# A change to a kernel

A Trainium2 kernel in raw Bass. Each change is traced through the code before it is run; then its result is given, and at the end why.

## The inputs

From the reference program:

~~~python
kernel_name = 'mk_seq_preln_d1_jaxref_r8_f59ed2'
_drawn_inputs = setup_inputs
def setup_inputs(seed: int=0):
    np.random.seed(seed)
    _w = jnp.asarray
    def _L0_attn_setup():
        import jax, jax.numpy as jnp
        import numpy as np
        NUM_HEADS = 16
        def _stablemax3_s(x):
            pos = 1.0 + x * (1.0 + 0.5 * x * (1.0 + x / 3.0))
            neg = 1.0 / (1.0 - x * (1.0 - 0.5 * x * (1.0 - x / 3.0)))
            return jnp.where(x >= 0, pos, neg)
        def stablemax3(logits, axis=-1):
            logits = logits - jnp.max(logits, axis=axis, keepdims=True)
            s = _stablemax3_s(logits)
            return s / jnp.sum(s, axis=axis, keepdims=True)
        key = jax.random.key(seed)
        k1, k2, k3 = jax.random.split(key, 3)
        B, S, D = (2, 256, 128)
        x = jax.random.normal(k1, (B, S, D), dtype=jnp.float32)
        w_qkv = jax.random.normal(k2, (3 * D, D), dtype=jnp.float32) * 0.02
        w_out = jax.random.normal(k3, (D, D), dtype=jnp.float32) * 0.02
        b_out = jnp.zeros((D,), dtype=jnp.float32)
        return {'x': x, 'w_qkv': w_qkv, 'w_out': w_out, 'b_out': b_out}
    _L0_attn_in = _L0_attn_setup()
    def _L0_ffn_setup():
        import jax, jax.numpy as jnp
        import numpy as np
        B, S, D, F, E, K = (4, 256, 128, 512, 4, 2)
        key = jax.random.key(seed)
        k = jax.random.split(key, 6)
        x = jax.random.normal(k[0], (B, S, D), jnp.float32)
        router_w = jax.random.normal(k[1], (D, E), jnp.float32) * D ** (-0.5)
        router_b = jnp.zeros((E,), jnp.float32)
        w1 = jax.random.normal(k[2], (E, D, F), jnp.float32) * 0.02
        w3 = jax.random.normal(k[3], (E, D, F), jnp.float32) * 0.02
        w2 = jax.random.normal(k[4], (E, F, D), jnp.float32) * 0.02
        return {'x': x, 'router_w': router_w, 'router_b': router_b, 'w1': w1, 'w3': w3, 'w2': w2}
    _L0_ffn_in = _L0_ffn_setup()
    _d = {'L0_attn_x': _L0_attn_in['x'], 'L0_attn_w_qkv': _L0_attn_in['w_qkv'], 'L0_attn_w_out': _L0_attn_in['w_out'], 'L0_attn_b_out': _L0_attn_in['b_out'], 'L0_ffn_router_w': _L0_ffn_in['router_w'], 'L0_ffn_router_b': _L0_ffn_in['router_b'], 'L0_ffn_w1': _L0_ffn_in['w1'], 'L0_ffn_w3': _L0_ffn_in['w3'], 'L0_ffn_w2': _L0_ffn_in['w2']}
    _x0 = _d['L0_attn_x']
    _d['L0_attn_x'] = jax.random.normal(jax.random.fold_in(jax.random.key(seed), 1), (32, 256, 128), dtype=_x0.dtype)
    del _x0
    return _d
def setup_inputs(seed=0):
    import zlib
    import numpy as np
    out = dict(_drawn_inputs(seed))
    spreads = {'L0_attn_b_out': (0.0, 0.1), 'L0_ffn_router_b': (0.0, 0.8)}
    factors = {'L0_attn_w_qkv': 8.0,
     'L0_attn_w_out': 8.0,
     'L0_ffn_router_w': 8.0,
     'L0_ffn_w1': 6.373,
     'L0_ffn_w3': 6.343,
     'L0_ffn_w2': 6.352}
    for name, (base, spread) in spreads.items():
        noise = np.random.default_rng([zlib.crc32(name.encode()), seed]).standard_normal(out[name].shape)
        drawn = base * np.exp(spread * noise) if base else spread * noise
        out[name] = jnp.asarray(drawn.astype(out[name].dtype))
    for name, factor in factors.items():
        out[name] = (out[name] * factor).astype(out[name].dtype)
    return out
~~~

## The kernel

This version passes the check below. Parts that the changes do not touch are left out, as marked.

~~~python
import concourse.bass as bass
from concourse import mybir
from contextlib import ExitStack
def attention_then_experts_kernel(nc: bass.Bass, x: bass.AP, w_qkv: bass.AP, w_out: bass.AP, b_out: bass.AP,
                                  router_w: bass.AP, router_b: bass.AP, w1: bass.AP, w3: bass.AP, w2: bass.AP,
                                  out: bass.AP):
    F32 = mybir.dt.float32
    F32R = mybir.dt.float32r
    ALU = mybir.AluOpType
    ACT = mybir.ActivationFunctionType
    AX = mybir.AxisListType
    B, S, D = x.shape
    E, _, F = w1.shape
    H = 16
# ... lines 15 to 17 left out
    C = S // 128
    G = H // 4
    FB = F // 128
    NB = E * FB
    U = G * C
    TILE = 32
    TERMS = 4
    HALF = 32
    MROW = 2 * HALF
    ROWS = MROW + 2
    GP = H // 2
# ... lines 29 to 34 left out
    with ctx:
        def sb(name, shape, dt=F32):
            return ctx.enter_context(nc.sbuf_tensor(name, shape, dt))
        def sem(name):
            return ctx.enter_context(nc.semaphore(name))
        ident = sb("ident", [128, 128])
# ... lines 41 to 56 left out
        qk = sb("qk", [128, 2 * S])
        qk_split = sb("qk_split", [128, 2, 2, S], F32R)
        q_tile = sb("q_tile", [128, G, S], F32R)
        k_tile = sb("k_tile", [128, G, S], F32R)
        k_stack = [sb(f"k_stack{i}", [128, GP, S], F32R) for i in range(2)]
        q_pad = [sb(f"q_pad{i}", [128, GP, 2, S], F32R) for i in range(2)]
        v_pad = [sb(f"v_pad{i}", [128, C, H, 48]) for i in range(2)]
        mx = sb("mx", [128, H, C])
        m_split = sb("m_split", [64, 128], F32R)
# ... lines 66 to 77 left out
        mean_var = sb("mean_var", [128, 2 * C, 2])
        eps_all = sb("eps_all", [128, 2 * C])
# ... lines 80 to 83 left out
        ln_var = sb("ln_var", [128, 2 * C])
        rstd0 = sb("rstd0", [128, 2 * C])
# ... lines 86 to 105 left out
        sc = ctx.enter_context(nc.psum_tensor("sc", [128, 2, 4 * S], F32))
        banks = ctx.enter_context(nc.psum_tensor("banks", [128, 3, 2 * S], F32))
        up_b, up_a = banks[:, 0, :], banks[:, 1, :]
        pv = banks[:, 2, :].rearrange("p (a t) -> p a t", a=2)
        spare = banks[:, 1:3, :].rearrange("p a t -> p (a t)")
        router_out = up_b[:, C * D:C * D + C * E].rearrange("p (c e) -> p c e", c=C)
        misc = ctx.enter_context(nc.psum_tensor("misc", [128, 512], F32))
        late_sets = ((up_a, up_b), (sc[:, 0, 0:2 * S], sc[:, 0, 2 * S:4 * S]), (sc[:, 1, 0:2 * S], sc[:, 1, 2 * S:4 * S]))
        late_router = banks[:, 2, C * D:C * D + C * E].rearrange("p (c e) -> p c e", c=C)
        b_bank = [banks[:, 2, :] if u in (3, 5, 7) else up_b for u in range(UP)]
        score_buf = [(sc[:, 0, :], sc[:, 1, :], spare)[u % 3] for u in range(U)]
        def qk_out_of(m):
# ... lines 118 to 125 stand in the diff
        ld_w1 = sem("ld_w1")
        ld_w3 = sem("ld_w3")
        ld_experts = sem("ld_experts")
# ... lines 129 to 131 left out
        blank = [sem(f"blank{i}") for i in range(2)]
# ... lines 133 to 139 left out
        agg_ok = sem("agg_ok")
        var_ok = sem("var_ok")
        lnv_ok = sem("lnv_ok")
        rstd0_ok = sem("rstd0_ok")
        newton_step = sem("newton_step")
        rstd_ok = sem("rstd_ok")
# ... lines 146 to 152 left out
        qk_full = sem("qk_full")
        qk_out = sem("qk_out")
        qk_hi_ok = sem("qk_hi_ok")
        qk_ok = sem("qk_ok")
        v_full = sem("v_full")
        v_ok = sem("v_ok")
        qk_stored = sem("qk_stored")
        stacked = [sem(f"stacked{i}") for i in range(2)]
# ... lines 161 to 166 stand in the diff
        first_tiled = [sem(f"first_tiled{i}") for i in range(2)]
        m_stacked = [sem(f"m_stacked{i}") for i in range(2)]
        w_full = sem("w_full")
# ... lines 170 to 206 left out
        STORED = 16 * 3
        TILED = 16 * 2
        FIRST_TILED = 16 * 2 * TERMS
        STACKED = 16 * 3
# ... lines 211 to 214 left out
        def has(i, off):
            return not isinstance(i, int) or 0 <= no(i, off) < B
        def after(eng, s, count):
            if not isinstance(count, int) or count > 0:
                eng.wait_ge(s, count)
# ... lines 220 to 244 left out
        def blank_stacks(eng, par):
            if par == 0:
                eng.wait_ge(xn_ok, 1)
            eng.memset(k_stack[par][:].bitcast(F32), 1.0).then_inc(blank[par], 1)
            eng.memset(q_pad[par][:].bitcast(F32), 0.0).then_inc(blank[par], 1)
        def tile_group(tile, r, g):
            return tile[r::TERMS, g, :].bitcast(F32)
        def group_part(part, g):
            return qk_split[TILE * g:TILE * (g + 1), part % 2, part // 2, :].bitcast(F32)
        def store_queries(eng):
            for k in range(2):
                eng.dma_start(scratch[0][:, 2 * k:2 * k + 2, :],
                              qk_split[:, 0, k, :].unsqueeze(1).to_broadcast([128, 2, S]).bitcast(F32)).then_inc(qk_stored, 16)
        def store_keys(eng):
            both = qk_split[:, 1, :, :].rearrange("p a t -> p (a t)")
            eng.dma_start(scratch[1].rearrange("e (u a) t -> e u (a t)", u=2),
                          both.unsqueeze(1).to_broadcast([128, 2, 2 * S]).bitcast(F32)).then_inc(qk_stored, 16)
        def tile_part(of):
            return scratch[of].rearrange("(g e) r t -> (e r) g t", g=G)
# ... lines 264 to 267 left out
        def load_stack(eng, par):
            eng.dma_start(k_stack[par][0:MROW, :, :].bitcast(F32), stack_part()).then_inc(stacked[par], 16)
        def load_pad(eng, par):
            for j in range(2):
                eng.dma_start(q_pad[par][HALF * j:HALF * (j + 1), :, j, :].bitcast(F32),
                              pad_part(j)).then_inc(stacked[par], 16)
        block = ctx.enter_context(nc.Block())
        @block.sync
        def _(sp):
# ... lines 277 to 293 left out
            def first_half(i, off):
# ... lines 295 to 304 left out
                if has(i, off + 1):
# ... lines 306 to 308 left out
                    if isinstance(i, int) and n == 0:
                        sp.wait_ge(first_tiled[1], TILED)
                    store_keys(sp)
                    if isinstance(i, int) and n == -1:
                        for r, part in enumerate((1, 3, 1, 3)):
                            sp.dma_start(tile_group(k_tile, r, 0), group_part(part, 0)).then_inc(first_tiled[0], 16)
# ... lines 315 to 321 left out
                if has(i, off + 1):
                    sp.wait_ge(qk_stored, stored_qk)
                    after(sp, s_full, scored)
                    if isinstance(i, int) and n == -1:
                        sp.dma_start(k_tile[:, 1:G, :].bitcast(F32), tile_part(1)[:, 1:G, :]).then_inc(first_tiled[1], 16)
                    else:
                        sp.dma_start(k_tile[:].bitcast(F32), tile_part(1)).then_inc(tiled, 16)
                        sp.dma_start(q_tile[:].bitcast(F32), tile_part(0)).then_inc(tiled, 16)
                    after(sp, w_full, w_used)
                    if isinstance(i, int) and 0 <= n + 1 < 2:
                        sp.wait_ge(blank[par], 2)
                    if not (isinstance(i, int) and n == -1):
                        load_stack(sp, par)
                    load_pad(sp, par)
                if isinstance(i, int) and n == 1:
                    sp.dma_start(w2_sb[:], w2.rearrange("e (c p) d -> p (e c) d", p=128)).then_inc(ld_experts, 16)
# ... lines 338 to 343 stand in the diff
                added, out_at = value(n - 1), address((n - 2) * S * D)
                gates_at, gates_read = value(GATE * n), value(16 * (n - 1))
                xn_used, x_from = value(n + 3), address((n + 3) * S * D)
                if has(i, off + 3):
                    sp.wait_ge(xn_ok, xn_used)
# ... lines 349 to 357 stand in the diff
                    sp.dma_start(batch_at(out, out_at), y_acc[par][:]).then_inc(stored[par], 16)
                if has(i, off - 1) and not (isinstance(i, int) and n == B - 1):
                    par = (off - 1) % 2
# ... lines 361 to 372 left out
        def _(pool):
            nc.gpsimd.memset(ident[:], 0.0).then_inc(consts_ok, 1)
# ... lines 375 to 391 left out
            def low_weights(k, lo, hi):
                pool.wait_ge(w_hi_ok, k + 1)
                nc.gpsimd.tensor_tensor(lo[:].rearrange("p e f -> p (e f)"),
                                        hid[:, NB // 2 * k:NB // 2 * (k + 1), :].rearrange("p n t -> p (n t)"),
                                        hi[:].rearrange("p e f -> p (e f)").bitcast(F32),
                                        ALU.subtract).then_inc(split_ok, 1)
            def first_half(i, off):
                if has(i, off + 1) and not (isinstance(i, int) and no(i, off) == -1):
                    m = no(i, off) + 1
                    pool.wait_ge(qk_out, m)
                    after(pool, qk_stored, STORED * m)
                    if isinstance(i, int) and m == 1:
                        pool.wait_ge(first_tiled[0], FIRST_TILED)
                    whole = qk[:].rearrange("p (s t) -> p s t", s=2)
                    nc.gpsimd.tensor_tensor(qk_split[:, :, 0, :], whole, zero[:].unsqueeze(2).to_broadcast([128, 2, S]),
                                            ALU.add).then_inc(qk_hi_ok, 1)
                    pool.wait_ge(qk_hi_ok, m + 1)
                    nc.gpsimd.tensor_tensor(qk_split[:, :, 1, :], whole, qk_split[:, :, 0, :].bitcast(F32),
                                            ALU.subtract).then_inc(qk_ok, 1)
                if isinstance(i, int) and no(i, off) == 0:
                    low_weights(0, w1_lo, w1_hi)
                if isinstance(i, int) and no(i, off) == 1:
                    low_weights(1, w3_lo, w3_hi)
                    pool.wait_ge(proj_ok, 4)
                    nc.gpsimd.tensor_tensor(proj_hi[:].rearrange("p s d -> p (s d)"),
                                            proj_T[:, 0:2, :].rearrange("p s d -> p (s d)"),
                                            zero[:].to_broadcast([128, 2 * D]), ALU.add).then_inc(proj_split_ok, 1)
                    pool.wait_ge(proj_split_ok, 1)
                    nc.gpsimd.tensor_tensor(proj_lo[:].rearrange("p s d -> p (s d)"),
                                            proj_T[:, 0:2, :].rearrange("p s d -> p (s d)"),
                                            proj_hi[:].rearrange("p s d -> p (s d)").bitcast(F32),
                                            ALU.subtract).then_inc(proj_split_ok, 1)
# ... lines 424 to 428 left out
            def second_half(i, off):
                lo, hi = (0 if has(i, off - 1) else C), (2 * C if has(i, off + 2) else C)
                if lo < hi:
# ... lines 432 to 436 left out
                    pool.wait_ge(agg_ok, k + 1)
                    nc.gpsimd.tensor_tensor(var_eps[:, s], mean_var[:, s, 1], eps_all[:, s], ALU.add).then_inc(var_ok, 1)
# ... lines 439 to 441 left out
                    pool.wait_ge(rstd0_ok, k + 1)
                    nc.gpsimd.tensor_tensor(newton[:, s], rstd0[:, s], rstd0[:, s], ALU.mult).then_inc(newton_step, 1)
# ... lines 444 to 453 left out
                    nc.gpsimd.tensor_tensor(rstd[:, s], rstd0[:, s], newton[:, s], ALU.mult).then_inc(rstd_ok, 1)
# ... lines 455 to 466 left out
                if has(i, off - 1):
# ... lines 468 to 470 left out
                    nc.gpsimd.tensor_tensor(xn2_hi[:], xn2_T[:], zero[:].to_broadcast([128, S]),
                                            ALU.add).then_inc(xn2_hi_ok, 1)
                    pool.wait_ge(xn2_hi_ok, m + 1)
                    nc.gpsimd.tensor_tensor(xn2_lo[:], xn2_T[:], xn2_hi[:].bitcast(F32),
                                            ALU.subtract).then_inc(xn2_lo_ok, 1)
                    if settled(no(i, off)) and has(i, off + 2):
# ... lines 477 to 479 left out
                        nc.gpsimd.tensor_tensor(xn_split[:, 0, :], xn_T[:], zero[:].to_broadcast([128, S]),
                                                ALU.add).then_inc(xn_hi_ok, 1)
                        pool.wait_ge(xn_hi_ok, n - 1)
                        nc.gpsimd.tensor_tensor(xn_split[:, 1, :], xn_T[:], xn_split[:, 0, :].bitcast(F32),
                                                ALU.subtract).then_inc(xn_lo_ok, 1)
# ... lines 485 to 488 left out
                    nc.gpsimd.tensor_tensor(above[:].rearrange("p c i j -> p (c i j)"),
                                            above[:].rearrange("p c i j -> p (c i j)"),
                                            equal[:].rearrange("p c i j -> p (c i j)"),
                                            ALU.add).then_inc(rank_step, 1)
                    j, step = E // 2, 2
                    while j:
                        pool.wait_ge(rank_step, RANK * m + step)
                        dst = above[:, :, :, 0:j] if j > 1 else rank[:].unsqueeze(3)
                        nc.gpsimd.tensor_tensor(dst, above[:, :, :, 0:j], above[:, :, :, j:2 * j],
                                                ALU.add).then_inc(rank_step, 1)
# ... lines 499 to 501 left out
                if has(i, off):
# ... lines 503 to 505 left out
                    nc.gpsimd.tensor_tensor(x_resb[:], x_res[:], b_out_all[:].unsqueeze(1).to_broadcast([128, C, D]),
                                            ALU.add).then_inc(xres_ok, 1)
            def drain():
                m, k, s = B - 1, B + 2, slice(0, C)
                pool.wait_ge(agg_ok, k + 1)
                nc.gpsimd.tensor_tensor(var_eps[:, s], mean_var[:, s, 1], eps_all[:, s], ALU.add).then_inc(var_ok, 1)
                pool.wait_ge(var_ok, k + 1)
                nc.gpsimd.tensor_tensor(half_var[:, s], var_eps[:, s], minus_half[:, s], ALU.mult).then_inc(newton_step, 1)
                pool.wait_ge(rstd0_ok, k + 1)
                nc.gpsimd.tensor_tensor(newton[:, s], rstd0[:, s], rstd0[:, s], ALU.mult).then_inc(newton_step, 1)
# ... lines 516 to 518 left out
                nc.gpsimd.tensor_tensor(newton[:, s], newton[:, s], three_halves[:, s], ALU.add).then_inc(newton_step, 1)
                pool.wait_ge(newton_step, 4 * k + 4)
                nc.gpsimd.tensor_tensor(rstd[:, s], rstd0[:, s], newton[:, s], ALU.mult).then_inc(rstd_ok, 1)
# ... lines 522 to 526 left out
                nc.gpsimd.tensor_tensor(above[:].rearrange("p c i j -> p (c i j)"),
                                        above[:].rearrange("p c i j -> p (c i j)"),
                                        equal[:].rearrange("p c i j -> p (c i j)"), ALU.add).then_inc(rank_step, 1)
                j, step = E // 2, 2
                while j:
                    pool.wait_ge(rank_step, RANK * m + step)
                    dst = above[:, :, :, 0:j] if j > 1 else rank[:].unsqueeze(3)
                    nc.gpsimd.tensor_tensor(dst, above[:, :, :, 0:j], above[:, :, :, j:2 * j],
                                            ALU.add).then_inc(rank_step, 1)
                    j, step = j // 2, step + 1
            over_batches(pool, first_half, second_half)
# ... lines 538 to 543 stand in the diff
                    act.preload_act_table_set("silu_and_others")
                def square(u):
                    if not has(i, off):
                        return
                    k = U * n + u
# ... lines 549 to 552 left out
                def silu(u):
                    if not has(i, off - 2):
                        return
                    k = UP * (n - 2) + u
# ... lines 557 to 572 stand in the diff
                        act.wait_ge(consts_v, 3 + 2 * par)
                    act.wait_ge(v_full, m + 1)
# ... lines 575 to 580 stand in the diff
                    nc.scalar.copy(o_T[:], pv).then_inc(o_ok, 1)
                def attention_T_copied():
                    m = n - 1
                    act.wait_ge(attnT_full, m + 1)
                    after(act, res_full, m)
                    nc.scalar.copy(attn_T[:], misc[:, 0:S]).then_inc(attnT_ok, 1)
# ... lines 587 to 589 left out
                if settled(n):
                    if has(i, off + 1):
                        values_copied()
                    silu(1)
                    values_T_copied()
                    square(2)
                    silu(2)
                    square(3)
                    silu(3)
                    square(4)
                    silu(4)
                    square(5)
                    silu(5)
                    square(6)
                    attention_T_copied()
                    silu(6)
                    square(7)
                    silu(7)
                    return
                if early:
# ... lines 610 to 616 stand in the diff
                silu(1)
                if not early:
                    square(2)
                silu(2)
                if not early:
                    square(3)
                silu(3)
                if not early:
                    square(4)
                silu(4)
# ... lines 627 to 631 left out
                silu(5)
# ... lines 633 to 637 left out
            def second_half(i, off):
# ... lines 639 to 641 left out
                def high_weights(k, hi):
                    nc.scalar.copy(hi[:].rearrange("p e f -> p (e f)"),
                                   hid[:, NB // 2 * k:NB // 2 * (k + 1), :].rearrange("p n t -> p (n t)")
                                   ).then_inc(w_hi_ok, 1)
                def log_of(g):
                    act.wait_ge(poly_ok, U * n + C * (g + 1))
                    nc.scalar.activation(poly[:, C * g:C * (g + 1), :], poly[:, C * g:C * (g + 1), :], ACT.Ln,
                                         bias=2.0).then_inc(ln_ok, 1)
                def weights_of(g):
                    act.wait_ge(ln_ok, G * n + g + 1)
                    nc.scalar.activation(poly[:, C * g:C * (g + 1), :], poly[:, C * g:C * (g + 1), :], ACT.Exp,
                                         scale=-1.0).then_inc(p_ok, 1)
                if has(i, off):
                    log_of(0)
# ... lines 656 to 669 stand in the diff
                    nc.scalar.dma_start(hid[:, NB // 2:NB, :].rearrange("p (e k) t -> p e (k t)", e=E),
                                        w3.rearrange("e d f -> d e f")).then_inc(ld_w3, 16)
                if isinstance(i, int) and n == -1:
                    act.wait_ge(ld_w1, 16)
# ... lines 674 to 679 stand in the diff
                    log_of(2)
                    weights_of(0)
                    weights_of(1)
# ... lines 683 to 685 left out
                for g in range(G):
                    if settled(n):
                        break
                    if has(i, off) and g < G - 1:
# ... lines 690 to 692 left out
                if has(i, off - 1):
# ... lines 694 to 696 left out
                    nc.scalar.activation(exp_l[:], shifted[:], ACT.Exp).then_inc(exp_ok, 1)
            def drain():
                def silu(m, u):
                    k = UP * m + u
                    act.wait_ge(a_full, k + 1)
                    after(act, hid_ok, k - 1 if u > 1 else k - u)
                    nc.scalar.activation(silu_a[:, u % 2, :], late_set(m, u)[0], ACT.Silu).then_inc(silu_ok, 1)
                m, k, s = B - 1, B + 2, slice(0, C)
                act.preload_act_table_set("silu_and_others")
                act.wait_ge(pv_full, G * B)
                act.wait_ge(oq_full, B - 1)
                nc.scalar.copy(o_T[:], pv).then_inc(o_ok, 1)
# ... lines 709 to 712 left out
                nc.scalar.copy(attn_T[:], misc[:, 0:S]).then_inc(attnT_ok, 1)
# ... lines 714 to 717 left out
                nc.scalar.activation(ln_var[:, s], var_eps[:, s], ACT.Ln).then_inc(lnv_ok, 1)
                act.wait_ge(lnv_ok, k + 1)
                act.wait_ge(rstd_ok, k)
                nc.scalar.activation(rstd0[:, s], ln_var[:, s], ACT.Exp, scale=-0.5).then_inc(rstd0_ok, 1)
# ... lines 722 to 729 left out
                nc.scalar.activation(exp_l[:], shifted[:], ACT.Exp).then_inc(exp_ok, 1)
# ... lines 731 to 735 left out
        def _(dve):
# ... lines 737 to 751 left out
            def attention_added(i, off):
# ... lines 753 to 757 left out
                nc.vector.tensor_tensor(y_acc[par][:].rearrange("p c d -> p (c d)"), misc[:, 0:C * D],
                                        x_resb[:].rearrange("p c d -> p (c d)"), ALU.add).then_inc(y_ok, C)
# ... lines 760 to 825 left out
            def second_half(i, off):
                n = no(i, off)
                def router_T():
# ... lines 829 to 832 left out
                    nc.vector.tensor_copy(xn2_T[:], misc[:, 0:S]).then_inc(xn2_out, 1)
                lo, hi = (0 if has(i, off - 1) else C), (2 * C if has(i, off + 2) else C)
# ... lines 835 to 841 left out
                def means():
# ... lines 843 to 845 left out
                    last.then_inc(agg_ok, 1)
# ... lines 847 to 850 left out
                def scores_max(u):
                    dve.wait_ge(s_full, U * (n + 1) + u + 1)
                    by_row = mx[:].rearrange("p (g j) c -> p j c g", j=2)
                    nc.vector.tensor_reduce(by_row[:, :, :, u], score_buf[u].rearrange("p (j c t) -> p j c t", j=2, c=C),
                                            AX.X, ALU.min, negate=True).then_inc(s_used, 1)
                def queries_and_keys_copied():
                    m = n + 2
                    dve.wait_ge(qk_full, m + 1)
                    if isinstance(i, int) and m == 0:
# ... lines 860 to 862 left out
                        nc.vector.tensor_tensor(qk_split[:, :, 1, :], whole, qk_split[:, :, 0, :].bitcast(F32),
                                                ALU.subtract).then_inc(qk_ok, 1)
                        return
                    after(dve, qk_ok, m)
                    nc.vector.tensor_copy(qk[:], qk_out_of(m)).then_inc(qk_out, 1)
                def queries_T():
# ... lines 869 to 871 left out
                    nc.vector.tensor_copy(xn_T[:], misc[:, S:2 * S]).then_inc(xnT_ok, 1)
                def experts_added():
                    m, par = n - 2, off % 2
                    dve.wait_ge(down_full, m + 1)
                    nc.vector.tensor_tensor(y_acc[par][:], up_b[:, 0:C * D].rearrange("p (c d) -> p c d", c=C), y_acc[par][:], ALU.add).then_inc(acc_ok, 1)
                def biased_logits():
# ... lines 878 to 880 left out
                    nc.vector.tensor_tensor(logits[:], router_out, router_b_all[:].unsqueeze(1).to_broadcast([128, C, E]),
                                            ALU.add).then_inc(lg_ok, 1)
                def shifted_logits():
# ... lines 884 to 888 left out
                    nc.vector.tensor_tensor(shifted[:], logits[:], top_l[:].unsqueeze(2).to_broadcast([128, C, E]),
                                            ALU.subtract).then_inc(shift_ok, 1)
                def maxima_out():
# ... lines 892 to 901 stand in the diff
                    nc.vector.tensor_tensor(above[:], l_j, l_i, ALU.is_gt)
                    nc.vector.tensor_tensor(equal[:], l_j, l_i, ALU.is_equal).then_inc(compared, 1)
                def gate_step(k):
# ... lines 905 to 909 left out
                    if k == 1:
                        dve.wait_ge(gates_ok, GATE * m + 1)
                        op = nc.vector.tensor_reduce(chosen_sum[:], chosen[:], AX.X, ALU.add)
# ... lines 913 to 951 left out
                if isinstance(i, int) and n == -2:
                    projections()
                    dve.wait_ge(rstd_ok, 1)
                    for c in range(C):
                        last = nc.vector.tensor_scalar(xn[:, c, :], x_in[:, c, :], mean_var[:, C + c, 0:1],
                                                       rstd[:, C + c:C + c + 1], ALU.subtract, ALU.mult)
# ... lines 958 to 964 left out
                for u in range(U):
                    if u == 6 and has(i, off - 1):
# ... lines 967 to 972 stand in the diff
                    maxima_out()
                if has(i, off - 1):
                    biased_logits()
                    shifted_logits()
                if has(i, off + 2) and not (isinstance(i, int) and n == -1):
# ... lines 978 to 984 stand in the diff
                        gate_step(k)
                if has(i, off + 3):
                    input_statistics(n + 3)
            def drain():
# ... lines 989 to 998 left out
                def normalized():
                    by_head = misc[:].rearrange("p (a j b e) -> p a j b e", a=C * G // 2, j=4, e=16)
                    dve.wait_ge(oq_full, B)
                    nc.vector.reciprocal(den_r[:], misc[:].rearrange("p (h e) -> p h e", e=16)[:, :, HD]).then_inc(den_ok, 1)
# ... lines 1003 to 1011 left out
                def attention_added():
# ... lines 1013 to 1015 left out
                    for c in range(C):
                        nc.vector.tensor_tensor(y_acc[par][:, c, :], misc[:, c * D:(c + 1) * D],
                                                x_resb[:, c, :], ALU.add).then_inc(y_ok, 1)
                def statistics():
# ... lines 1020 to 1026 left out
                    last.then_inc(agg_ok, 1)
                def normalized_sum():
                    dve.wait_ge(rstd_ok, k + 1)
                    dve.wait_ge(agg_ok, k + 1)
# ... lines 1031 to 1035 left out
                def up_operand():
                    dve.wait_ge(xn2T_full, B)
                    nc.vector.tensor_copy(q_tile[:, 0, :], misc[:, 0:S]).then_inc(xn2_hi_ok, 1)
                    dve.wait_ge(xn2_hi_ok, B)
                    nc.vector.tensor_tensor(q_tile[:, 1, :], misc[:, 0:S], q_tile[:, 0, :].bitcast(F32),
                                            ALU.subtract).then_inc(xn2_lo_ok, 1)
                    dve.wait_ge(xn2_lo_ok, m)
                    dve.wait_ge(lg_full, m)
                    nc.vector.tensor_copy(xn2_T[:], misc[:, 0:S]).then_inc(xn2_out, 1)
                def router():
# ... lines 1046 to 1054 left out
                    nc.vector.tensor_tensor(shifted[:], logits[:], top_l[:].unsqueeze(2).to_broadcast([128, C, E]),
                                            ALU.subtract).then_inc(shift_ok, 1)
# ... lines 1057 to 1062 left out
                def chosen_gates():
# ... lines 1064 to 1067 left out
                    nc.vector.tensor_reduce(chosen_sum[:], chosen[:], AX.X, ALU.add).then_inc(gates_ok, 1)
# ... lines 1069 to 1115 left out
        def _(pe):
# ... lines 1117 to 1122 left out
            def spare_products(dst, count):
                for _ in range(count):
                    nc.tensor.matmul(dst[:, 0:128], ident[:], ident[:], start=True, stop=True)
# ... lines 1126 to 1130 left out
            def weighted_values(i, off, g):
                n, par = no(i, off), off % 2
                pe.wait_ge(p_ok, G * n + g + 1)
                if g == 0:
                    pe.wait_ge(v_ok, n + 1)
# ... lines 1136 to 1138 left out
                    if has(i, off + 1):
                        pe.wait_ge(s_used, U * (n + 1) + 6)
# ... lines 1141 to 1173 left out
            def late_operand(m):
                return (xn2_hi[:], xn2_lo[:]) if m == LATE else (q_tile[:, 0, :], q_tile[:, 1, :])
            def late_up_a(m, u):
                if m == LATE and u < 3:
                    pe.wait_ge(poly_ok, U * B)
# ... lines 1179 to 1183 left out
            def late_up_b(m, u):
                if m > LATE or u > 2:
                    pe.wait_ge(hid_ok, late_used(m, u))
# ... lines 1187 to 1197 stand in the diff
                    pe.wait_ge(poly_ok, U * m + u - 1)
                dst = distance_buf(m, u)
                for c in range(C):
                    last = nc.tensor.matmul(dst[:, 2 * c * S:2 * (c + 1) * S], k_stack[par][0:ROWS, u, c * 128:(c + 1) * 128],
                                            q_pad[par][0:ROWS, u, :, :].rearrange("p j t -> p (j t)"), start=True, stop=True)
                last.then_inc(w_full, 1)
            def output_projection(i, off):
# ... lines 1205 to 1207 left out
                for c in range(C):
                    last = nc.tensor.matmul(misc[:, c * D:(c + 1) * D], attn_T[:, c * 128:(c + 1) * 128],
                                            proj_T[:, 3, :], start=True, stop=True)
                last.then_inc(res_full, 1)
            def first_half(i, off):
# ... lines 1213 to 1217 left out
                def distance(u):
                    if has(i, off):
                        distances(i, off, u)
                def values():
                    if not has(i, off + 1):
                        return
                    m = n + 1
                    if isinstance(i, int) and m == 0:
# ... lines 1226 to 1231 stand in the diff
                    last.then_inc(v_full, 1)
                def spares(count):
                    if isinstance(i, int) and 0 <= n <= 1:
                        spare_products(up_b if n == 0 else banks[:, 2, :], count)
                def values_T():
# ... lines 1237 to 1240 left out
                    if has(i, off + 1):
                        pe.wait_ge(v_ok, n + 2)
                    else:
                        pe.wait_ge(xn2_out, m)
                        if has(i, off):
                            pe.wait_ge(m_ok, n + 1)
# ... lines 1247 to 1259 left out
                if settled(n):
# ... lines 1261 to 1267 left out
                    distance(3)
# ... lines 1269 to 1272 left out
                    distance(4)
                    up_a_unit(i, off - 2, 4)
                    distance(5)
                    up_b_unit(i, off - 2, 4)
                    up_a_unit(i, off - 2, 5)
                    distance(6)
                    attention_T()
                    up_a_unit(i, off - 2, 6)
                    distance(7)
                    up_b_unit(i, off - 2, 5)
# ... lines 1283 to 1288 stand in the diff
                values()
                if isinstance(i, int) and n == 1:
                    distance(2)
                    weighted_values(i, off - 1, 1)
                    distance(3)
                    weighted_values(i, off - 1, 2)
                    distance(4)
                    weighted_values(i, off - 1, 3)
                    distance(5)
                    values_T()
                    distance(6)
                    spares(2)
                    distance(7)
                    attention_T()
                    spares(2)
# ... lines 1304 to 1334 left out
            def second_half(i, off):
# ... lines 1336 to 1339 left out
                def scores(g):
                    m, par = n + 1, (off + 1) % 2
                    if isinstance(i, int) and m == 0:
                        pe.wait_ge(first_tiled[min(g, 1)], (FIRST_TILED, TILED)[min(g, 1)])
# ... lines 1344 to 1346 left out
                    else:
# ... lines 1348 to 1351 left out
                        pe.wait_ge(s_used, U * m + 2 * g - 1)
# ... lines 1353 to 1386 left out
                def queries_operand():
                    m = n + 2
                    pe.wait_ge(xn_ok, m + 1)
                    after(pe, v_ok, m)
                    if has(i, off - 1):
                        pe.wait_ge(xn2_out, n)
                    for c in range(C):
                        last = nc.tensor.transpose(misc[:, S + c * 128:S + (c + 1) * 128], xn[:, c, :], ident[:])
                    last.then_inc(xnT_full, 1)
                def router_logits():
                    m = n - 1
                    pe.wait_ge(xn2_out, m + 1)
                    after(pe, acc_ok, m)
                    for c in range(C):
# ... lines 1401 to 1408 stand in the diff
                        pe.wait_ge(xnT_ok, n + 3)
                    for part in range(2):
                        last = nc.tensor.matmul(misc[32 * part:32 * (part + 1), 0:128],
                                                   mx[:].rearrange("p h c -> p (h c)"), ident[:], start=True, stop=True)
                    last.then_inc(mT_full, 1)
                def queries_and_keys():
                    m = n + 2
                    pe.wait_ge(xnT_ok, m + 1)
                    if has(i, off + 1) and not (isinstance(i, int) and m == 1):
                        pe.wait_ge(m_ok, n + 2)
                    dst = qk_out_of(m)
                    if settled(n):
                        if isinstance(i, int) and n == 2:
                            pe.wait_ge(proj_split_ok, 2)
                        pe.wait_ge(xn_lo_ok, n - 1)
                        for s in range(2):
                            last = exact(dst[:, s * S:(s + 1) * S], (proj_hi[:, s, :], proj_lo[:, s, :]),
                                         (xn_split[:, 0, :], xn_split[:, 1, :]))
                        last.then_inc(qk_full, 1)
                        return
                    nc.tensor.matmul(dst[:, 0:S], proj_T[:, 0, :], xn_T[:], start=True, stop=True)
                    nc.tensor.matmul(dst[:, S:2 * S], proj_T[:, 1, :], xn_T[:], start=True,
                                     stop=True).then_inc(qk_full, 1)
# ... lines 1432 to 1468 left out
                if filling:
                    spare_products(up_b, 4)
# ... lines 1471 to 1474 left out
                if filling:
                    spare_products(up_b, 4)
# ... lines 1477 to 1479 left out
                if filling:
                    spare_products(up_b, 4)
                down(1, 1)
# ... lines 1483 to 1496 stand in the diff
                    spare_products(up_b, 3)
                    queries_and_keys()
# ... lines 1499 to 1502 left out
                if has(i, off + 2) and not (isinstance(i, int) and n <= 0):
                    queries_operand()
                if has(i, off + 1) and not (isinstance(i, int) and -1 <= n <= 0):
# ... lines 1506 to 1513 stand in the diff
                    up_b_unit(i, off - 1, 0)
                if has(i, off + 2) and not (isinstance(i, int) and -1 <= n <= 0):
                    queries_and_keys()
# ... lines 1517 to 1608 left out
~~~

## The check

Each version is built for the chip and then run in the instruction-level simulator with its race detector on. The run must end, and the outputs must be finite and agree with the reference within bounds. A version can fail by a data race, a semaphore race, a deadlock, NaN or inf, wrong values, a read of memory that it has not written, or a refusal by the build. The simulator fills memory that was never written with NaN and refuses most reads of bytes that still belong to an earlier tile. The race detector takes semaphore waits and drains, with what follows from them, as order. Queue order serves between TensorE's matmuls and transposes, except in the row-tile case below; on another engine it does not order a compute instruction's write after an earlier compute instruction's read, whatever the distance. It also counts as data races, when nothing orders them, two engines on one PSUM bank and 32-partition quadrant, reads included; two matmuls from different row tiles of one tiling mode into one bank and quadrant; and two Pool instructions in which different Q7 cores both read or both write the same 16 partitions, the cores being counted from each operand's start partition. A wait on an engine's compute instruction covers its earlier compute instructions. Most reads of SBUF or PSUM bytes last written under another tensor's name are refused, padding included.

## Change 1, to the kernel above

~~~diff
--- before.py
+++ after.py
@@ -118,8 +118,10 @@
             return up_b if isinstance(m, int) and m == 1 else misc[:]
         low = banks[:, 0:2, :].rearrange("p a t -> p (a t)")
         def distance_buf(m, u):
-            if isinstance(m, int) and 0 <= m < 2:
-                return (sc[:, 0, :], sc[:, 1, :], (spare, low)[m])[u % 3]
+            if isinstance(m, int) and m == 0:
+                return (spare, sc[:, 0, :], sc[:, 1, :])[u % 3]
+            if isinstance(m, int) and m == 1:
+                return (sc[:, 0, :], sc[:, 1, :], low)[u % 3]
             return sc[:, u % 2, :]
         ld_proj = sem("ld_proj")
         ld_bias = sem("ld_bias")
@@ -161,6 +163,11 @@
         s_full = sem("s_full")
         s_used = sem("s_used")
         mT_full = sem("mT_full")
+        mT_early = sem("mT_early")
+        mx_early_hi = sem("mx_early_hi")
+        m_early_ok = sem("m_early_ok")
+        m_early = sem("m_early")
+        m_late = sem("m_late")
         mx_hi_ok = sem("mx_hi_ok")
         m_ok = sem("m_ok")
         tiled = sem("tiled")
@@ -338,6 +345,9 @@
                 if has(i, off):
                     after(sp, xres_ok, res_used)
                     sp.dma_start(x_res[:], batch_at(x, y_from)).then_inc(xr_loaded, 16)
+            def maxima_rows(part, half):
+                return sp.dma_start(q_pad[0][MROW + part:MROW + part + 1, half * GP // 2:(half + 1) * GP // 2, :, :].bitcast(F32),
+                                    m_split[32 * part + H * half:32 * part + H * (half + 1), :].bitcast(F32))
             def second_half(i, off):
                 n = no(i, off)
                 m_split_at = value(n + 2)
@@ -349,9 +359,17 @@
                     sp.dma_start(x_in[:], batch_at(x, x_from)).then_inc(x_loaded, 16)
                 if has(i, off + 1):
                     par = (off + 1) % 2
+                    if isinstance(i, int) and n == -1:
+                        sp.wait_ge(m_early_ok, 1)
+                        maxima_rows(0, 0).then_inc(m_early, 16)
+                        maxima_rows(1, 0).then_inc(m_early, 16)
                     sp.wait_ge(m_ok, m_split_at)
-                    sp.dma_start(q_pad[par][MROW:ROWS, :, :, :].bitcast(F32),
-                                 m_split[:].bitcast(F32)).then_inc(m_stacked[par], 16)
+                    if isinstance(i, int) and n == -1:
+                        maxima_rows(0, 1).then_inc(m_late, 16)
+                        maxima_rows(1, 1).then_inc(m_stacked[0], 16)
+                    else:
+                        sp.dma_start(q_pad[par][MROW:ROWS, :, :, :].bitcast(F32),
+                                     m_split[:].bitcast(F32)).then_inc(m_stacked[par], 16)
                 if has(i, off - 2):
                     par = off % 2
                     sp.wait_ge(acc_ok, added)
@@ -538,6 +556,12 @@
             drain()
         @block.scalar
         def _(act):
+            def input_variance(k, s):
+                act.wait_ge(agg_ok, k + 1)
+                nc.scalar.activation(ln_var[:, s], mean_var[:, s, 1], ACT.Ln, bias=eps_all[:, 0:1]).then_inc(lnv_ok, 1)
+                act.wait_ge(lnv_ok, k + 1)
+                after(act, rstd_ok, k)
+                nc.scalar.activation(rstd0[:, s], ln_var[:, s], ACT.Exp, scale=-0.5).then_inc(rstd0_ok, 1)
             def first_half(i, off):
                 n = no(i, off)
                 if has(i, off - 2):
@@ -557,16 +581,6 @@
                     act.wait_ge(a_full, k + 1)
                     after(act, hid_ok, k - 1 if u > 1 else k - u)
                     nc.scalar.activation(silu_a[:, u % 2, :], up_a[:], ACT.Silu).then_inc(silu_ok, 1)
-                silu(0)
-                if isinstance(i, int) and n == -1:
-                    act.wait_ge(qk_ok, 1)
-                    store_queries(nc.scalar)
-                    for r, part in enumerate((0, 0, 2, 2)):
-                        nc.scalar.dma_start(tile_group(q_tile, r, 0), group_part(part, 0)).then_inc(first_tiled[0], 16)
-                    act.wait_ge(qk_stored, STORED)
-                    nc.scalar.dma_start(q_tile[:, 1:G, :].bitcast(F32), tile_part(0)[:, 1:G, :]).then_inc(first_tiled[1], 16)
-                    act.wait_ge(blank[0], 1)
-                    load_stack(nc.scalar, 0)
                 def values_copied():
                     m, par = n + 1, (off + 1) % 2
                     if isinstance(i, int) and m < 2:
@@ -575,6 +589,18 @@
                     after(act, pv_full, G * (m - 1))
                     nc.scalar.copy(v_pad[par][:, :, :, 16:16 + HD],
                                    misc[:, 0:C * D].rearrange("p (c h d) -> p c h d", c=C, d=HD)).then_inc(v_ok, 1)
+                silu(0)
+                if isinstance(i, int) and n == -1:
+                    act.wait_ge(qk_ok, 1)
+                    store_queries(nc.scalar)
+                    for r, part in enumerate((0, 0, 2, 2)):
+                        nc.scalar.dma_start(tile_group(q_tile, r, 0), group_part(part, 0)).then_inc(first_tiled[0], 16)
+                    input_variance(1, slice(C, 2 * C))
+                    values_copied()
+                    act.wait_ge(qk_stored, STORED)
+                    nc.scalar.dma_start(q_tile[:, 1:G, :].bitcast(F32), tile_part(0)[:, 1:G, :]).then_inc(first_tiled[1], 16)
+                    act.wait_ge(blank[0], 1)
+                    load_stack(nc.scalar, 0)
                 def values_T_copied():
                     act.wait_ge(pv_full, G * n)
                     after(act, oq_full, n - 1)
@@ -610,7 +636,7 @@
                     square(2)
                     square(3)
                     square(4)
-                if has(i, off + 1):
+                if has(i, off + 1) and not (isinstance(i, int) and n == -1):
                     values_copied()
                 if has(i, off - 1):
                     values_T_copied()
@@ -656,14 +682,8 @@
                 if settled(n):
                     log_of(1)
                 lo, hi = (0 if has(i, off - 1) else C), (2 * C if has(i, off + 2) else C)
-                if lo < hi:
-                    k = n + 2
-                    s = slice(lo, hi)
-                    act.wait_ge(agg_ok, k + 1)
-                    nc.scalar.activation(ln_var[:, s], mean_var[:, s, 1], ACT.Ln, bias=eps_all[:, 0:1]).then_inc(lnv_ok, 1)
-                    act.wait_ge(lnv_ok, k + 1)
-                    after(act, rstd_ok, k)
-                    nc.scalar.activation(rstd0[:, s], ln_var[:, s], ACT.Exp, scale=-0.5).then_inc(rstd0_ok, 1)
+                if lo < hi and not (isinstance(i, int) and n == -1):
+                    input_variance(n + 2, slice(lo, hi))
                 if isinstance(i, int) and n == -2:
                     nc.scalar.dma_start(hid[:, 0:NB // 2, :].rearrange("p (e k) t -> p e (k t)", e=E),
                                         w1.rearrange("e d f -> d e f")).then_inc(ld_w1, 16)
@@ -674,6 +694,8 @@
                     high_weights(0, w1_hi)
                     act.wait_ge(xnT_full, 2)
                     nc.scalar.copy(xn_T[:], misc[:, S:2 * S]).then_inc(xnT_ok, 1)
+                    act.wait_ge(qk_full, 2)
+                    nc.scalar.copy(qk[:], qk_out_of(1)).then_inc(qk_out, 1)
                     act.wait_ge(ld_w3, 16)
                     high_weights(1, w3_hi)
                 if settled(n):
@@ -892,10 +914,22 @@
                     m = n + 1
                     dve.wait_ge(mT_full, m + 1)
                     after(dve, m_stacked[off % 2], pair_count(i, off, 16))
+                    if isinstance(i, int) and m == 0:
+                        dve.wait_ge(m_early, 32)
                     nc.vector.tensor_scalar(m_split[:], misc[0:64, 0:128], 1.0, None, ALU.add).then_inc(mx_hi_ok, 1)
                     dve.wait_ge(mx_hi_ok, m + 1)
                     nc.vector.scalar_tensor_tensor(m_split[32:64, :], misc[32:64, 0:128], 1.0,
                                                    m_split[32:64, :].bitcast(F32), ALU.add, ALU.subtract).then_inc(m_ok, 1)
+                def early_maxima_out():
+                    dve.wait_ge(mT_early, 1)
+                    for part in range(2):
+                        last = nc.vector.tensor_scalar(m_split[32 * part:32 * part + H, :], misc[32 * part:32 * part + H, 0:128],
+                                                       1.0, None, ALU.add)
+                    last.then_inc(mx_early_hi, 1)
+                    dve.wait_ge(mx_early_hi, 1)
+                    nc.vector.scalar_tensor_tensor(m_split[32:32 + H, :], misc[32:32 + H, 0:128], 1.0,
+                                                   m_split[32:32 + H, :].bitcast(F32),
+                                                   ALU.add, ALU.subtract).then_inc(m_early_ok, 1)
                 def compare():
                     l_j = logits[:].unsqueeze(2).to_broadcast([128, C, E, E])
                     l_i = logits[:].unsqueeze(3).to_broadcast([128, C, E, E])
@@ -967,6 +1001,8 @@
                         router_T()
                     if has(i, off + 1):
                         scores_max(u)
+                    if u == 4 and isinstance(i, int) and n == -1:
+                        early_maxima_out()
                 if has(i, off - 2):
                     experts_added()
                 if has(i, off + 1):
@@ -978,7 +1014,7 @@
                     queries_T()
                 if has(i, off - 1):
                     compare()
-                if has(i, off + 2):
+                if has(i, off + 2) and not (isinstance(i, int) and n == -1):
                     queries_and_keys_copied()
                 if has(i, off - 1):
                     for k in range(GATE):
@@ -1187,11 +1223,20 @@
                 up(u, late_set(m, u)[1], w3_hi, w3_lo, b_full, late_operand(m))
             def distances(i, off, u):
                 m, par = no(i, off), off % 2
-                if u == 0:
+                if isinstance(i, int) and m == 0:
+                    if u == 0:
+                        pe.wait_ge(stacked[0], STACKED)
+                        pe.wait_ge(m_early, 32)
+                    if u < 3:
+                        pe.wait_ge(s_used, U - 2 + u)
+                    if u == 4:
+                        pe.wait_ge(m_late, 16)
+                        pe.wait_ge(m_stacked[0], 16)
+                elif u == 0:
                     pe.wait_ge(s_used, U * (m + 1))
                     pe.wait_ge(stacked[par], pair_count(i, off, STACKED))
                     pe.wait_ge(m_stacked[par], pair_count(i, off, 16))
-                elif isinstance(i, int) and m < 2:
+                if isinstance(i, int) and m < 2:
                     if u > 2:
                         pe.wait_ge(poly_ok, U * m + u - 2)
                 elif u > 1:
@@ -1226,6 +1271,8 @@
                         pe.wait_ge(qk_ok, 1)
                     else:
                         pe.wait_ge(qk_out, m)
+                    if isinstance(i, int) and m == 1:
+                        pe.wait_ge(m_ok, 1)
                     for c in range(C):
                         last = nc.tensor.matmul(misc[:, c * D:(c + 1) * D], xn_T[:, c * 128:(c + 1) * 128],
                                                 proj_T[:, 2, :], start=True, stop=True)
@@ -1283,6 +1330,15 @@
                     up_a_unit(i, off - 2, 7)
                     up_b_unit(i, off - 2, 6)
                     up_b_unit(i, off - 2, 7)
+                    return
+                if isinstance(i, int) and n == 0:
+                    distance(1)
+                    distance(2)
+                    values()
+                    for u in range(3, U):
+                        distance(u)
+                        spares(2)
+                    spares(8)
                     return
                 distance(0)
                 distance(1)
@@ -1401,8 +1457,18 @@
                         cs = slice(c * 128, (c + 1) * 128)
                         last = nc.tensor.matmul(router_out[:, c, :], xn2_T[:, cs], rw[:], start=True, stop=True)
                     last.then_inc(lg_full, 1)
+                def early_maxima_T():
+                    pe.wait_ge(s_used, U // 2)
+                    pe.wait_ge(v_ok, 1)
+                    for part in range(2):
+                        last = nc.tensor.matmul(misc[32 * part:32 * part + H, 0:128],
+                                                mx[:, 0:H // 2, :].rearrange("p h c -> p (h c)"), ident[:],
+                                                start=True, stop=True)
+                    last.then_inc(mT_early, 1)
                 def maxima_T():
                     pe.wait_ge(s_used, U * (n + 2))
+                    if isinstance(i, int) and n == -1:
+                        pe.wait_ge(m_early_ok, 1)
                     if has(i, off - 1):
                         pe.wait_ge(xn2_out, n)
                     if settled(n) and has(i, off + 2) or isinstance(i, int) and n == -1:
@@ -1483,14 +1549,19 @@
                 if has(i, off - 1):
                     router_operand()
                 down(1, 2)
+                if isinstance(i, int) and n == -1:
+                    early_maxima_T()
+                    queries_operand()
+                    spare_products(up_b, 3)
                 score(3)
-                if isinstance(i, int) and n <= 0:
+                if isinstance(i, int) and n == 0:
                     queries_operand()
                 down(1, 3)
                 if isinstance(i, int) and n == -1:
-                    spare_products(up_b, 3)
+                    queries_and_keys()
+                    spare_products(misc[:, S:2 * S], 8)
+                    distances(0, 0, 0)
                     maxima_T()
-                    queries_and_keys()
                 if isinstance(i, int) and n == 0:
                     spare_products(up_b, 12)
                     maxima_T()
@@ -1506,8 +1577,6 @@
                     maxima_T()
                 if has(i, off - 1):
                     router_logits()
-                if isinstance(i, int) and n == -1:
-                    spare_products(up_a, 14)
                 if has(i, off - 1):
                     up_a_unit(i, off - 1, 0)
                 if has(i, off - 1):
~~~

### Trace

1. The diff, hunk by hunk.
 - `distance_buf`: batch 0 rotates (spare, sc0, sc1); batch 1 keeps (sc0, sc1, low).
 - Five new semaphores.
 - SP: `maxima_rows` sends m_split rows to q_pad[0] rows 64/65 in halves; m_early, m_late, m_stacked[0].
 - ACT: `input_variance` factored out; at n == -1 it moves into first_half and `values_copied` moves earlier there; a copy of qk for batch 1 is added after the xn_T copy.
 - DVE: `early_maxima_out` after scores_max(4); `maxima_out` waits m_early 32; `queries_and_keys_copied` is dropped at n == -1.
 - PE: new waits in `distances`, a wait on m_ok in `values`, an n == 0 branch, `early_maxima_T`, reordered n == -1 work, `distances(0, 0, 0)` called early.

2. Shapes. H=16, S=256, C=2, G=4, U=8, GP=8. sc is [128,2,1024] fp32, 8 KiB, banks 0-3; banks is [128,3,512], banks 4-6; misc is bank 7. up_b = bank 4, up_a = bank 5, pv = bank 6, spare = banks 5-6, low = banks 4-5. score_buf[u] is (sc0, sc1, spare)[u%3]: u=5 spare, u=6 sc0, u=7 sc1.

3. Does the distance rotation meet the last score readers? distances(0,0,u): u=0 uses spare and waits s_used ≥ 6, so scores_max 0..5 are done; the last spare user is u=5. u=1 uses sc0, waits 7, covering u=6. u=2 uses sc1, waits 8. All close. u=3 reuses spare and waits poly_ok ≥ 1; u=4 waits 2; u=7 waits 5. Each is the poly of the buffer's previous user, u-3.

4. Batch 1 with m=1: u=0 takes the `elif u == 0` arm, then `if isinstance(i, int) and m < 2` has u > 2 false. u=3 waits poly_ok ≥ 8+1. For u=0 the following `elif u > 1` is skipped for m<2 and for m≥2 with u=0 is false. m=1 u=0 on sc0: batch 0 left u=7 in (spare, sc0, sc1)[1] = sc0 and u=6 in spare, u=5 in sc1. Score 1 units reuse the banks at n == 0; scores(g) waits on left-out lines may include poly_ok. With batch 0 formerly ending u=6 on sc0, u=7 on sc1, the first score of batch 1 on sc0 needed u=6's poly, and on sc1 u=7's. Now score(0) fills sc0 and sc1 and needs u=7 (sc0) and u=5 (sc1); spare needs u=6. Scores of batch 1 start in second_half n == 0. Lines 1340-1351 are only partly printed; `else:` lines 1348-1351 and 1344-1346 are left out. A wait for poly_ok 8 before score 0 would cover all; the printed lines cannot decide this.

5. First_half at n == 0 in PE: u=0 of batch 0 was issued at n == -1; the new branch runs distance(1), distance(2), values(), then 3..7 with spares(2), then spares(8). spares writes up_b (bank 4) at n=0. Batch 0 distances use banks 0-3, 5, 6, so bank 4 is separate. Who reads bank 4? qk_out_of(1) = up_b, holding batch 1's q/k, now read by ACT `copy(qk[:], qk_out_of(1))` at n == -1. spares at n=0 follow values(), which waits qk_out ≥ m = 1 for m=1 (no qk_out comes from batch 0, whose copy returns early). So qk_out ≥ 1 means the ACT copy finished: closed.

6. Spare products in second_half n=-1 after queries_and_keys: `spare_products(misc[:, S:2 * S], 8)` writes bank 7 columns 256-383. queries_operand wrote misc[:, 256:512], transposes that ACT reads into xn_T after xnT_full ≥ 2. queries_and_keys waits xnT_ok ≥ m+1 = 2 (m=1), so ACT's read is done. `m_ok` there is skipped for m == 1. Is any other engine on bank 7 meanwhile? early_maxima_out (DVE) reads misc[0:16] and [32:48], columns 0-127, in bank 7, quadrants 0 and 1. PE transposes of queries_operand write misc[:, 256:512] on all partitions right after early_maxima_T. That is the same bank and the same quadrants as the DVE reads.

7. Question: does anything order queries_operand after early_maxima_out, or before it? Order on PE: early_maxima_T (mT_early increment), queries_operand, spare up_b, score(3). queries_operand's waits at n=-1: `xn_ok ≥ m + 1` with m=1, so xn_ok ≥ 2; `after(pe, v_ok, m)` gives v_ok ≥ 1; has(i, off-1) is false. xn_ok 2 comes from normalising batch 1's input, which is on DVE or Pool; the position decides. The printed DVE text: `if isinstance(i, int) and n == -2:` writes xn with tensor_scalar after rstd_ok 1. For n=-1 the writer sits in left-out lines (967-972 shows only router_T and scores_max). If xn for batch 1 is written before the loop on DVE, then xn_ok 2 precedes early_maxima_out and gives no cover.

8. The other side: DVE's read starts after mT_early ≥ 1, which covers early_maxima_T only; the transposes come immediately behind it. scalar reads at u=4 in DVE order follow scores_max(4), which needs s_full 5. early_maxima_T waits s_used ≥ 4 (scores_max 0..3). The DVE therefore runs scores_max(4), then waits mT_early. PE's transposes need only xn_ok 2 and v_ok 1. If the xn write came after early_maxima_out on DVE, the xn_ok 2 wait would order everything: DVE's early reads precede. The xn write needs rstd_ok 2, from Pool after ACT's input_variance(1) moved earlier into first_half; this move serves an earlier xn. Lines 973-978 place: `maxima_out()` then `queries_T` at `has(i, off+2) and not (n == -1)`. The normalisation site is unseen.

9. Is maxima_T guarded? It waits s_used ≥ 8, m_early_ok ≥ 1, xnT_ok ≥ 2. It writes misc[0:64, 0:128] after DVE's early reads: m_early_ok closes. spare_products on misc precede it, and follow queries_and_keys only through xnT_ok 2 — and distances(0,0,0) after them waits s_used 6. scores_max(5) lies after early_maxima_out in DVE order, but the spares are before that wait. Between spares on misc and early_maxima_out: score(3) precedes the spares on PE; scores(3) waits s_used ≥ U*m+2g-1 = 5 in the printed line, i.e. scores_max(4), just before early_maxima_out. That leaves the spares unordered too unless xn_ok 2 follows the early reads.

10. Where could xn for n=-1 be written? If DVE normalises after scores_max(some u≥5) or outside the loop after it, PE's queries_operand before score(3) would wait on xn_ok 2; scores_max(6) needs score(3). Left-out lines 1345-1351 do not tell. In the older code queries_operand came after score(3), and ACT's input_variance(1) ran in second_half after log_of; xn placed in DVE before the loop would have delayed scores_max behind it. The old placement therefore plausibly was at a mid-loop unit, but the `for u` body as printed shows `if u == 6 and has(i, off - 1)`, then unshown or diff lines 967-972: the hunk context gives `router_T()`, `if has(i, off + 1): scores_max(u)`, `if has(i, off - 2)`, `experts_added`, `if has(i, off + 1): maxima_out`. So the loop holds no xn write, and neither does the stretch from loop to maxima_out. After `maxima_out` come biased_logits, queries_T, compare; no xn write fits there either, and maxima_out waits mT_full, which PE raises after queries_and_keys. DVE's xn write for n=-1 must thus sit before the loop (lines 958-964), unless another engine makes it.

11. If so, xn_ok 2 precedes scores_max(0) on DVE. Neither covers the early read. On the PE, the transposes into bank 7 run while DVE reads bank 7 quadrants 0 and 1 in `tensor_scalar` and `scalar_tensor_tensor`. The Trainium skill's PSUM page says a TensorE write and a VectorE read of one bank and quadrant collide even at disjoint columns.

12. Remaining places. m_split: early DMAs read rows 0-15 and 32-47; maxima_out waits m_early 32. q_pad row writes cover disjoint rows and halves. m_early_ok then m_ok waits precede the DMAs. values() waits m_ok ≥ 1 before writing misc for batch 1: it closes DVE's read of maxima. ACT's values_copied at n=-1 reads misc 0:256 before early_maxima_T, which waits v_ok 1. The qk copy on ACT waits qk_full 2; Pool's reads wait qk_out ≥ 1. No deadlock: PE queries_and_keys needs xnT_ok 2, ACT copies after xnT_full 2.

13. Forecast: the transposes of `queries_operand` against `early_maxima_out` in bank 7 are met first, a PSUM bank conflict nothing printed orders; the unseen scores waits of step 4 are a lesser doubt. The verdict is a data race.

Verdict before the run: it fails with a data race (chance of passing: 22 in 100).

### Result

The version deadlocked.

~~~text
DeadlockException: Deadlock detected!
simulate(): machine quiescent with 54 timeline(s) still parked — deadlock:
  core 0 I-1146: parked on SemWait { wait: SyncWait { sync_type: semaphore, id: 133, ant_name: Some("qk_ok"), wait_mode: sem_ge_imm, wait_value: Some(1), wait_reg: None }, receive_overhead_ns: 4 }
  core 0 I-2131: parked on SemWait { wait: SyncWait { sync_type: semaphore, id: 125, ant_name: Some("xnT_full"), wait_mode: sem_ge_imm, wait_value: Some(1), wait_reg: None }, receive_overhead_ns: 7 }
  core 0 I-3558: parked on SemWait { wait: SyncWait { sync_type: semaphore, id: 126, ant_name: Some("xnT_ok"), wait_mode: sem_ge_imm, wait_value: Some(1), wait_reg: None }, receive_overhead_ns: 29 }
[cut]
~~~

## Trying a fix

The message, cut after three of 54 parked timelines, shows waits for `xnT_ok` 1, `xnT_full` 1 and `qk_ok` 1. At n == -2, `queries_and_keys` has m = 0 and waits for `xnT_ok` 1; `queries_T`, likely the `xnT_full` waiter, needs batch 0's transposes, which only `queries_operand` issues. Change 1 narrowed its guard from `n <= 0` to `n == 0`, and the new early call covers only -1; the later call excludes n <= 0. So n == -2 has no call, and `qk_ok` 1, awaited by `act` before `store_queries`, cannot follow. The guard must admit -2 again, at its old place. Behind it stands the bank conflict of step 11: the early transposes also need `m_early_ok` 1, since putting them before `early_maxima_T` would only meet the `xn_T` copy instead.

~~~diff
--- before.py
+++ after.py
@@ -1552,8 +1552,9 @@
                 if isinstance(i, int) and n == -1:
                     early_maxima_T()
+                    pe.wait_ge(m_early_ok, 1)
                     queries_operand()
                     spare_products(up_b, 3)
                 score(3)
-                if isinstance(i, int) and n == 0:
+                if isinstance(i, int) and n in (-2, 0):
                     queries_operand()
                 down(1, 3)
~~~

Batch 0 gets its transposes back, so `xnT_full`, `xnT_ok` and `qk_ok` can reach 1. The added wait orders both early reads of bank 7 before the transposes. It closes no cycle: `early_maxima_out` follows `scores_max(4)`, whose scores come from `score(2)`, already queued. The remaining risk is the left-out waits of `scores` for batch 1 against the rotated buffers, and the left-out readers of the distances; a wait for all eight units would cover them, so passing is likelier than not. Chance of passing: 77 in 100.

The patched version passed the check.

The run confirms that restoring n == -2 and adding the wait passes; it was not run on a chip. No run tested the restored guard without the `m_early_ok` wait, so the bank conflict is not proven. The wait also holds back `spare_products(up_b, 3)` and `score(3)` until `early_maxima_out` ends. The same wait in `maxima_T` is redundant. The `xnT_full` waiter was a guess, marked likely. The early reads of bank 7 are three instructions, two `tensor_scalar` and one `scalar_tensor_tensor`, not two; the wait covers all three. That `score(2)` is queued before `early_maxima_T` rests on lines left out.

## Why change 1 failed

The deciding rule comes from the code: a wait cannot end when every increment that would satisfy it is either missing or stands behind a wait that needs it. Before the change, the guard `n <= 0` admitted n = -2 and supplied the first increment. A chip would hang too; the Trainium skill's "Debugging Trainium Hangs" lists unsatisfiable semaphore waits as a cause of hangs. That is not run.

The trace in hindsight. Step 12 went wrong: "No deadlock: PE queries_and_keys needs xnT_ok 2, ACT copies after xnT_full 2". It tested only n = -1 and assumed that the first increment, at n = -2, still happened. Step 1 reduced the guard hunk to "reordered n == -1 work". Running `if isinstance(i, int) and n == 0:` and the later `n <= 0` exclusion for n = -2 would have shown that no call remains.

The conflict of steps 6 to 11 is a separate matter. The printed waits `xn_ok` ≥ 2 and `v_ok` ≥ 1 do not show that the transposes into `misc` follow `early_maxima_out`, but step 10 only inferred where `xn` is written, so the race stays likely, and no run showed it. The deadlock comes a trip earlier, so step 13 was wrong that the bank conflict is met first. The patched version puts `pe.wait_ge(m_early_ok, 1)` before those transposes, which orders them, and the later spares into `misc`, after the early reads.

To carry over. When a guard over pipeline trips is narrowed because one trip got its own call, list every trip the old guard admitted, prologue trips included, and check that each still issues the increment its waiters count on.
